# A change to a kernel

A Trainium2 kernel in raw Bass. Each change is traced through the code before it is run; then its result is given, and at the end why.

## The inputs

From the reference program:

~~~python
kernel_name = 'mk_conv_seq_d2_conv_nchw128_r4_f4dc82'
~~~

The reference program's inputs, by name, type and shape:

~~~text
x: float32 [32, 32, 16, 16]
L0_conv_ln1_w: float32 [32]
L0_conv_ln2_w: float32 [32]
L0_conv_dw_w: float32 [16, 1, 3, 3]
L0_conv_dw_b: float32 [16]
L0_conv_qkvl_w: float32 [32, 16, 1, 1]
L0_conv_qkvl_b: float32 [32]
L0_conv_fc1_w: float32 [128, 32, 1, 1]
L0_conv_fc1_b: float32 [128]
L0_conv_pos_w: float32 [128, 1, 3, 3]
L0_conv_pos_b: float32 [128]
L0_conv_fc2_w: float32 [32, 128, 1, 1]
L0_conv_fc2_b: float32 [32]
L1_conv_Wq: float32 [32, 32]
L1_conv_bq: float32 [32]
L1_conv_Wk: float32 [32, 32]
L1_conv_bk: float32 [32]
L1_conv_Wv: float32 [32, 32]
L1_conv_bv: float32 [32]
~~~

## The kernel

This version passes the check below.

~~~python
from contextlib import ExitStack
import concourse.bass as bass
from concourse import mybir
ALU = mybir.AluOpType
ACT = mybir.ActivationFunctionType
F32 = mybir.dt.float32
AX_X = mybir.AxisListType.X
P = 128
C = 32
G = P // C
B = 32
SIDE = 16
NPIX = SIDE * SIDE
HALVES = 2
BH = B // G // HALVES
COLS = BH * NPIX
BANK = 512
NB = COLS // BANK
C2, C4 = C // 2, C // 4
HID = 128
ROW = SIDE + 1
PROWS = (SIDE + 2) * BH + 1
PADDED = PROWS * ROW
INNER = BH * ROW + 1
ROWS = SIDE * BH
PAIRS = BH // 2
CLASSES = 4
POOLED = NPIX // 4
UNITS = BH * G
TILES = HALVES * G
BATCH_ORDER = [0, 2, 1, 3]
LN_EPS = 1e-5
TAPS = [(dy, dx) for dy in (-1, 0, 1) for dx in (-1, 0, 1)]
CENTRE = 4
ATTN_TAP_ORDER = [4, 0, 1, 2, 3, 5, 6, 7, 8]
ATTN_PE_TAPS = 4
ATTN_DVE_TAPS = len(ATTN_TAP_ORDER) - ATTN_PE_TAPS
ATTN_STEPS = NB * ATTN_PE_TAPS
MLP_PE_TAPS = [3, 3, 3, 3, 3, 3, 3, 4]
def mlp_tap_order():
    order, tail = [], []
    for i in range(TILES):
        own = [(i, tap) for tap in range(MLP_PE_TAPS[i], 9)]
        lead = own[:len(own) // 2]
        for j in range(max(len(tail), len(lead))):
            order += tail[j:j + 1] + lead[j:j + 1]
        tail = own[len(own) // 2:]
    return order + tail
TAP_ORDER = mlp_tap_order()
DVE_AT = {"m1": 4, "X0": 31, "keys0": 33, "values0": 35}
TAPS_AFTER_UNIT = [0, 0, 1, 1, 1, 1, 1, 1, 1, 1, 1, 1, 0, 0, 0, 0]
CONV7_AT = (3, 6)
EXP_PARTS = [range(0, 3), range(3, 9), range(9, UNITS)]
AV_LAG = 9
TAPS_DONE = {at: n + 1 for n, at in enumerate(TAP_ORDER)}
def columns(sizes):
    at, out = 0, {}
    for name, n in sizes:
        out[name] = (at, at + n)
        at += n
    return out, at
FIRST_COLS, FIRST_N = columns([("centre", P), ("ident", P), ("mean", P), ("ln1_w", 1), ("ln2_w", 1)])
SECOND_COLS, SECOND_N = columns([
    ("attn_w", 9), ("attn_b", 1), ("qk_w", 2 * G * C4),
    ("qk_brow", 2 * G * C4), ("ones", P), ("pool", CLASSES * P), ("keep", P), ("is_v", 1),
    ("attn_taps", ATTN_PE_TAPS * P),
])
THIRD_COLS, THIRD_N = columns([
    ("fc1_w", G * HID), ("fc1_b", 1), ("mlp_taps", P * 9), ("pos_w", 9), ("pos_b", 1),
    ("fc2_w", C), ("fc2_b", 1), ("wq", P), ("wk", P), ("wv", P), ("bq", 1), ("bk", 1), ("bv", P),
    ("minus_own", G),
])
def build(nc, x_in, first_in, second_in, third_in, out):
    with ExitStack() as ctx:
        def sb(name, shape):
            return ctx.enter_context(nc.sbuf_tensor(name, shape, F32))
        def sem(name):
            return ctx.enter_context(nc.semaphore(name))
        def half_sems(name):
            return [sem(f"{name}{H}") for H in range(HALVES)]
        ps = ctx.enter_context(nc.psum_tensor("ps", [P, 8, BANK], F32))
        x = sb("x", [P, HALVES, COLS])
        first = sb("first", [P, FIRST_N])
        second = sb("second", [P, SECOND_N])
        third = sb("third", [P, THIRD_N])
        padded = sb("padded", [P, HALVES * (1 + G), PADDED])
        acc = sb("acc", [P, TILES, COLS])
        eps_col = sb("eps_col", [P, 1])
        qk_tok = sb("qk_tok", [P, HALVES, PAIRS * CLASSES * 2 * G * C4])
        kf = sb("kf", [P, HALVES, PAIRS, P])
        qf = sb("qf", [P, HALVES, PAIRS, G * C4])
        att = sb("att", [P, HALVES, BH, C4])
        att_max = sb("att_max", [P, HALVES, BH])
        att_sum = sb("att_sum", [P, HALVES, BH])
        att_inv = sb("att_inv", [P, HALVES, BH])
        att_blocks = sb("att_blocks", [P, HALVES, BH, P])
        mix_w = sb("mix_w", [P, HALVES, BH, P])
        res1 = sb("res1", [P, HALVES, COLS])
        skip = sb("skip", [P, HALVES, COLS])
        m = sb("m", [P, HALVES, COLS])
        X = sb("X", [P, HALVES, COLS])
        v_tok = sb("v_tok", [P, HALVES * BH, 2, G, C])
        prob = sb("prob", [P, 2, G, 2, NPIX])
        k_bias = sb("k_bias", [P, G])
        smin = sb("smin", [P, HALVES * UNITS, 2])
        psum_row = sb("psum_row", [P, HALVES * BH, 2, G])
        inv_row = sb("inv_row", [P, HALVES * BH, 2, G])
        y_out = sb("y_out", [P, HALVES * BH, NPIX])
        def attn_acc(H):
            return acc[:, G * H, :]
        def squares(H):
            return acc[:, G * H + 1, :]
        def rstd(H):
            return acc[:, G * H + 2, :]
        def norm_parity(H):
            return acc[:, G * H + 3, :].rearrange("p (k n) -> p k n", k=CLASSES)
        def k_split(H):
            lo = HALVES + G * H
            return padded[:, lo:lo + G, :].rearrange("p n c -> p (n c)")[:, 0:G * COLS].rearrange(
                "p (g c) -> p g c", g=G)
        def c1(name):
            return first[:, FIRST_COLS[name][0]:FIRST_COLS[name][1]]
        def c2(name):
            return second[:, SECOND_COLS[name][0]:SECOND_COLS[name][1]]
        def c3(name):
            return third[:, THIRD_COLS[name][0]:THIRD_COLS[name][1]]
        def big(H):
            return ps[:, 4 * H:4 * H + NB, :]
        def conv_banks(H):
            return ps[:, 4 * H + NB:4 * H + 2 * NB, :]
        def small(H, which):
            return ps[:, 4 * H + NB + which, :]
        def flat(banks):
            return banks.rearrange("p n c -> p (n c)")
        def tap_view(buf, tap, bank=None):
            dy, dx = TAPS[tap]
            off = INNER + dy * BH * ROW + dx
            n = ROWS if bank is None else ROWS // NB
            off += 0 if bank is None else bank * n * ROW
            return padded[:, buf, off:off + n * ROW].rearrange("p (r s) -> p r s", s=ROW)[:, :, 0:SIDE]
        def rows(ap):
            return ap.rearrange("p (r s) -> p r s", s=SIDE)
        def by_batch(ap):
            return ap.rearrange("p (y b s) -> p b y s", b=BH, s=SIDE)
        def score_bank(H, u):
            return u % 3 if H == 0 else (4, 5, 6, 0, 1, 2)[u % 6]
        SCORES_AHEAD = (3, 6)
        def av_bank(H, b):
            return 3 if H == 0 else (7, 3)[b % 2]
        x_loaded = half_sems("x_loaded")
        first_loaded, second_loaded, third_loaded = sem("first_loaded"), sem("second_loaded"), sem("third_loaded")
        eps_set, attn_border_zeroed, kf_zeroed, blocks_zeroed, mlp_border_zeroed = (
            sem("eps_set"), sem("attn_border_zeroed"), sem("kf_zeroed"), sem("blocks_zeroed"),
            sem("mlp_border_zeroed"))
        centred, squared, var_ready, log_ready, rstd_ready, normed = (
            half_sems("centred"), half_sems("squared"), half_sems("var_ready"), half_sems("log_ready"),
            half_sems("rstd_ready"), half_sems("normed"))
        parity_split, qk_proj, qk_gelu, k_pooled, q_pooled, q_scaled = (
            half_sems("parity_split"), half_sems("qk_proj"), half_sems("qk_gelu"), half_sems("k_pooled"),
            half_sems("q_pooled"), half_sems("q_scaled"))
        att_scores, att_exp_in, att_exp, att_placed, att_turned, mix_ready = (
            half_sems("att_scores"), half_sems("att_exp_in"), half_sems("att_exp"), half_sems("att_placed"),
            half_sems("att_turned"), half_sems("mix_ready"))
        attn_conv_pe, attn_gelu, mixed, res1_ready = (
            half_sems("attn_conv_pe"), half_sems("attn_gelu"), half_sems("mixed"), half_sems("res1_ready"))
        attn_sum, skip_ready = half_sems("attn_sum"), half_sems("skip_ready")
        fc1_done, hid_gelu, conv_pe, conv_sum, conv_gelu = (
            sem("fc1_done"), sem("hid_gelu"), sem("conv_pe"), sem("conv_sum"), sem("conv_gelu"))
        fc2_done, X_ready = half_sems("fc2_done"), half_sems("X_ready")
        q_proj, q_ready, k_proj, k_low_ready, k_ready, v_proj, v_ready = (
            half_sems("q_proj"), half_sems("q_ready"), half_sems("k_proj"), half_sems("k_low_ready"),
            half_sems("k_ready"), half_sems("v_proj"), half_sems("v_ready"))
        k_bias_ready = sem("k_bias_ready")
        scores_done, min_ready, exp_done, v_scaled, av_done, y_ready, stored = (
            sem("scores_done"), sem("min_ready"), sem("exp_done"), sem("v_scaled"), sem("av_done"),
            sem("y_ready"), sem("stored"))
        dve_chain = sem("dve_chain")
        block = ctx.enter_context(nc.Block())
        @block.sync
        def _(sp):
            for H in range(HALVES):
                sp.dma_start(x[:, H, :], x_in[:, H * COLS:(H + 1) * COLS]).then_inc(x_loaded[H], 16)
            sp.dma_start(second[:, :], second_in).then_inc(second_loaded, 16)
            sp.dma_start(third[:, :], third_in).then_inc(third_loaded, 16)
            for beta in range(HALVES * BH):
                sp.wait_ge(y_ready, beta + 1)
                sp.dma_start(out[:, beta * NPIX:(beta + 1) * NPIX], y_out[:, beta, :]).then_inc(stored, 16)
            sp.wait_ge(stored, 16 * HALVES * BH)
        @block.gpsimd
        def _(pool):
            def zero_border(lo, hi, zeroed):
                tiles = padded[:, lo:hi, :]
                last_rows = (PROWS - 1 - BH) * ROW
                pool.memset(tiles[:, :, 0:BH * ROW], 0.0).then_inc(zeroed, 1)
                pool.memset(tiles[:, :, last_rows:PADDED], 0.0).then_inc(zeroed, 1)
                pool.memset(tiles[:, :, BH * ROW:last_rows].rearrange("p n (r s) -> p n r s", s=ROW)[:, :, :, 0:1],
                            0.0).then_inc(zeroed, 1)
            pool.memset(eps_col[:, :], LN_EPS).then_inc(eps_set, 1)
            zero_border(0, HALVES, attn_border_zeroed)
            pool.memset(kf[:, :, :, :], 0.0).then_inc(kf_zeroed, 1)
            pool.memset(att_blocks[:, :, :, :], 0.0).then_inc(blocks_zeroed, 1)
            zero_border(HALVES, HALVES + TILES, mlp_border_zeroed)
            pool.wait_ge(third_loaded, 16)
            for H in range(HALVES):
                pool.wait_ge(res1_ready[H], 1)
                pool.tensor_scalar(skip[:, H, :].rearrange("p (b y s) -> p b y s", b=BH, s=SIDE),
                                   by_batch(res1[:, H, :]), c3("fc2_b"), None, ALU.add).then_inc(skip_ready[H], 1)
        @block.tensor
        def _(pe):
            def centre(ln, H, src):
                for n in range(NB):
                    last = pe.matmul(big(H)[:, n, :], c1("centre"), src[:, H, n * BANK:(n + 1) * BANK],
                                     start=True, stop=True)
                last.then_inc(centred[H], 1)
            def variance(ln, H):
                pe.wait_ge(squared[H], ln + 1)
                for n in range(NB):
                    last = pe.matmul(big(H)[:, n, :], c1("mean"), squares(H)[:, n * BANK:(n + 1) * BANK],
                                     start=True, stop=True)
                last.then_inc(var_ready[H], 1)
            def qk(H):
                pe.wait_ge(parity_split[H], 1)
                pe.matmul(small(H, 0), c2("ones")[0:1, :],
                          c2("qk_brow")[0:1, :].unsqueeze(1).to_broadcast([1, PAIRS * CLASSES, 2 * G * C4]),
                          start=True, stop=False)
                for pair in range(PAIRS):
                    for cl in range(CLASSES):
                        at = (pair * CLASSES + cl) * 2 * G * C4
                        last = pe.matmul(small(H, 0)[:, at:at + 2 * G * C4],
                                         norm_parity(H)[:, cl, pair * P:(pair + 1) * P],
                                         c2("qk_w"), start=False, stop=(pair, cl) == (PAIRS - 1, CLASSES - 1))
                last.then_inc(qk_proj[H], 1)
            def attn_conv(H, first_step, last_step):
                pe.wait_ge(normed[H], 1)
                for step in range(first_step, last_step):
                    n, i = step // ATTN_PE_TAPS, step % ATTN_PE_TAPS
                    last = pe.matmul(big(H)[:, n, :], c2("attn_taps")[:, i * P:(i + 1) * P],
                                     tap_view(H, ATTN_TAP_ORDER[i], n), start=i == 0, stop=i == ATTN_PE_TAPS - 1)
                if last_step == ATTN_STEPS:
                    last.then_inc(attn_conv_pe[H], 1)
            def pool_queries(H):
                pe.wait_ge(qk_gelu[H], 1)
                q_cols = qk_tok[:, H, :].rearrange("p (a k w d) -> p a k w d", a=PAIRS, k=CLASSES, w=2)
                for cl in range(CLASSES):
                    last = pe.matmul(small(H, 1)[:, 64:64 + PAIRS * G * C4], c2("pool")[:, cl * P:(cl + 1) * P],
                                     q_cols[:, :, cl, 0, :], start=cl == 0, stop=cl == CLASSES - 1)
                last.then_inc(q_pooled[H], 1)
            def channel_scores(H):
                pe.wait_ge(k_pooled[H], 1)
                pe.wait_ge(q_scaled[H], 1)
                for b in BATCH_ORDER:
                    pair, half = b // 2, b % 2
                    lo = POOLED * half
                    last = pe.matmul(small(H, half)[:, 128 + pair * G * C4:128 + (pair + 1) * G * C4],
                                     kf[lo:lo + POOLED, H, pair, :], qf[lo:lo + POOLED, H, pair, :],
                                     start=True, stop=True)
                last.then_inc(att_scores[H], 1)
            def turn(H):
                pe.wait_ge(att_placed[H], 1)
                for b in range(BH):
                    last = pe.transpose(small(H, 0)[:, b * P:(b + 1) * P], att_blocks[:, H, b, :], c1("ident"))
                last.then_inc(att_turned[H], 1)
            def mix(H):
                pe.wait_ge(mix_ready[H], 1)
                pe.wait_ge(attn_gelu[H], 1)
                for s, b in enumerate(BATCH_ORDER):
                    at = b * NPIX
                    last = pe.matmul(big(H)[:, at // BANK, at % BANK:at % BANK + NPIX], mix_w[:, H, s, :],
                                     by_batch(attn_acc(H))[:, b, :, :], start=True, stop=True)
                last.then_inc(mixed[H], 1)
            def centre2(H):
                pe.wait_ge(res1_ready[H], 1)
                centre(1, H, res1)
            def fc1(i):
                H, g = i // G, i % G
                if g == 0:
                    pe.wait_ge(normed[H], 2)
                else:
                    pe.wait_ge(hid_gelu, i)
                w = c3("fc1_w")[:, g * HID:(g + 1) * HID]
                for n in range(NB):
                    last = pe.matmul(big(H)[:, n, :], w, m[:, H, n * BANK:(n + 1) * BANK], start=True, stop=True)
                last.then_inc(fc1_done, 1)
            def conv(i, banks=range(NB)):
                H, g = i // G, i % G
                pe.wait_ge(hid_gelu, i + 1)
                if g >= 1:
                    pe.wait_ge(conv_sum, TAPS_DONE[i - 1, MLP_PE_TAPS[i - 1]])
                for n in banks:
                    for tap in range(MLP_PE_TAPS[i]):
                        last = pe.matmul(conv_banks(H)[:, n, :], c3("mlp_taps")[:, tap * P:(tap + 1) * P],
                                         tap_view(HALVES + i, tap, n), start=tap == 0,
                                         stop=tap == MLP_PE_TAPS[i] - 1)
                if banks[-1] == NB - 1:
                    last.then_inc(conv_pe, 1)
            def fc2(H):
                pe.wait_ge(conv_gelu, G * (H + 1))
                for n in range(NB):
                    for part in range(2):
                        for g in range(G):
                            i = G * H + g
                            h = padded[:, HALVES + i, INNER:INNER + ROWS * ROW].rearrange(
                                "p (y b s) -> p b y s", b=BH, s=ROW)[:, :, :, 0:SIDE]
                            rhs = (h, by_batch(acc[:, i, :]))[part][:, 2 * n:2 * n + 2, :, :]
                            last = pe.matmul(big(H)[C * g:C * (g + 1), n, :], c3("fc2_w"), rhs,
                                             start=part == 0, stop=part == 1)
                last.then_inc(fc2_done[H], 1)
            def channel_proj(name, done, H, banks):
                for n in range(NB):
                    last = pe.matmul(banks[:, n, :], c3(name), X[:, H, n * BANK:(n + 1) * BANK],
                                     start=True, stop=True)
                last.then_inc(done[H], 1)
            def queries_and_keys(H):
                pe.wait_ge(X_ready[H], 1)
                channel_proj("wq", q_proj, H, big(H))
                channel_proj("wk", k_proj, H, conv_banks(H))
            def values(H):
                if H == 0:
                    pe.wait_ge(q_ready[0], 1)
                else:
                    pe.wait_ge(exp_done, UNITS)
                for b in range(BH):
                    for jt in range(2):
                        at = (2 * b + jt) * P
                        last = pe.matmul(ps[:, at // BANK, at % BANK:at % BANK + P],
                                         X[:, H, at:at + P], c3("wv"),
                                         start=True, stop=True)
                last.then_inc(v_proj[H], 1)
            def scores(H, u):
                b, g = u // G, u % G
                ahead = SCORES_AHEAD[H]
                if u == 0:
                    pe.wait_ge(q_ready[H], 1)
                    pe.wait_ge(k_ready[H], 1)
                    if H == 0:
                        pe.wait_ge(v_ready[0], 1)
                if H == 1 and u == 3:
                    pe.wait_ge(v_ready[1], 1)
                if u >= ahead:
                    pe.wait_ge(exp_done, UNITS * H + u - ahead + 1)
                for jt in range(2):
                    at = b * NPIX + jt * P
                    last = pe.matmul(ps[:, score_bank(H, u), jt * NPIX:(jt + 1) * NPIX],
                                     k_split(H)[:, g, at:at + P], m[:, H, b * NPIX:(b + 1) * NPIX],
                                     start=True, stop=True)
                last.then_inc(scores_done, 1)
            def weighted_values(H, b):
                beta = BH * H + b
                pe.wait_ge(v_scaled, beta + 1)
                if beta > 0 and (H, b) != (1, 0):
                    pe.wait_ge(y_ready, beta if H == 0 else max(BH, beta - 1))
                for jt in range(2):
                    for g in range(G):
                        last = pe.matmul(ps[C * g:C * (g + 1), av_bank(H, b), 0:NPIX], v_tok[:, beta, jt, g, :],
                                         prob[:, beta % 2, g, jt, :], start=jt == 0, stop=jt == 1)
                last.then_inc(av_done, 1)
            pe.wait_ge(first_loaded, 16)
            for H in range(HALVES):
                pe.wait_ge(x_loaded[H], 16)
                centre(0, H, x)
                variance(0, H)
            pe.wait_ge(second_loaded, 16)
            pe.wait_ge(attn_border_zeroed, 3)
            attn_conv(0, 0, 2)
            qk(0)
            attn_conv(0, 2, 4)
            pool_queries(0)
            attn_conv(0, 4, 5)
            pe.wait_ge(kf_zeroed, 1)
            channel_scores(0)
            attn_conv(0, 5, ATTN_STEPS)
            qk(1)
            pe.wait_ge(blocks_zeroed, 1)
            turn(0)
            attn_conv(1, 0, 2)
            pool_queries(1)
            attn_conv(1, 2, 3)
            mix(0)
            attn_conv(1, 3, 6)
            channel_scores(1)
            centre2(0)
            attn_conv(1, 6, ATTN_STEPS)
            variance(1, 0)
            turn(1)
            pe.wait_ge(third_loaded, 16)
            pe.wait_ge(mlp_border_zeroed, 3)
            mix(1)
            fc1(0)
            centre2(1)
            conv(0)
            variance(1, 1)
            fc1(1)
            fc1(2)
            conv(1)
            fc1(3)
            conv(2)
            fc1(4)
            conv(3)
            fc1(5)
            conv(4)
            fc1(6)
            conv(5)
            fc2(0)
            queries_and_keys(0)
            conv(6, range(0, 1))
            values(0)
            conv(6, range(1, NB))
            fc1(7)
            for u in range(UNITS):
                scores(0, u)
                if u == CONV7_AT[0]:
                    conv(7, range(0, 1))
                if u == CONV7_AT[1]:
                    conv(7, range(1, NB))
                if u >= 6 and u % G == 2:
                    weighted_values(0, (u - 6) // G)
            weighted_values(0, BH - 1)
            fc2(1)
            queries_and_keys(1)
            values(1)
            for u in range(UNITS):
                scores(1, u)
                if u >= AV_LAG and (u - AV_LAG) % G == 0:
                    weighted_values(1, (u - AV_LAG) // G)
            for b in range((UNITS - 1 - AV_LAG) // G + 1, BH):
                weighted_values(1, b)
        @block.scalar
        def _(act):
            def square(ln, H):
                act.wait_ge(centred[H], ln + 1)
                act.activation(squares(H), flat(big(H)), ACT.Square).then_inc(squared[H], 1)
            def inverse_root(ln, H):
                act.wait_ge(var_ready[H], ln + 1)
                act.activation(rstd(H), flat(big(H)), ACT.Ln, bias=eps_col[:, :]).then_inc(log_ready[H], 1)
                act.wait_ge(log_ready[H], ln + 1)
                act.activation(rstd(H), rstd(H), ACT.Exp, scale=-0.5).then_inc(rstd_ready[H], 1)
            def split_parities(H):
                act.wait_ge(normed[H], 1)
                whole = padded[:, H, INNER:INNER + ROWS * ROW].rearrange("p (y b s) -> p b y s", b=BH, s=ROW)
                for cl in range(CLASSES):
                    last = act.activation(
                        norm_parity(H)[:, cl, :].rearrange("p (b i j) -> p b i j", b=BH, j=SIDE // 2),
                        whole[:, :, cl // 2::2, cl % 2:SIDE:2], ACT.Copy)
                last.then_inc(parity_split[H], 1)
            def qk_act(H):
                act.wait_ge(qk_proj[H], 1)
                act.activation(qk_tok[:, H, :], small(H, 0), ACT.Gelu).then_inc(qk_gelu[H], 1)
            def scale_queries(H):
                act.wait_ge(q_pooled[H], 1)
                act.activation(qf[:, H, :, :].rearrange("p a d -> p (a d)"),
                               small(H, 1)[:, 64:64 + PAIRS * G * C4], ACT.Copy, scale=1.0 / 9.0
                               ).then_inc(q_scaled[H], 1)
            def channel_exp(H):
                act.wait_ge(att_exp_in[H], 1)
                act.activation(att[:, H, :, :], att[:, H, :, :], ACT.Exp).then_inc(att_exp[H], 1)
            def attn_act(H):
                act.wait_ge(second_loaded, 16)
                act.wait_ge(attn_sum[H], ATTN_DVE_TAPS + 1)
                act.activation(attn_acc(H), attn_acc(H), ACT.Gelu, bias=c2("attn_b")).then_inc(attn_gelu[H], 1)
            def hidden(i):
                act.wait_ge(fc1_done, i + 1)
                act.activation(tap_view(HALVES + i, CENTRE), rows(flat(big(i // G))),
                               ACT.Gelu, bias=c3("fc1_b")).then_inc(hid_gelu, 1)
            def conv_act(i):
                act.wait_ge(conv_sum, TAPS_DONE[i, 8])
                act.activation(acc[:, i, :], acc[:, i, :], ACT.Gelu, bias=c3("pos_b")).then_inc(conv_gelu, 1)
            def queries(H):
                act.wait_ge(q_proj[H], 1)
                act.activation(m[:, H, :], flat(big(H)), ACT.Identity, bias=c3("bq")).then_inc(q_ready[H], 1)
            def high_keys(H):
                act.wait_ge(k_bias_ready, 1)
                act.wait_ge(k_low_ready[H], 1)
                for g in range(2, G):
                    last = act.activation(k_split(H)[:, g, :], flat(conv_banks(H)),
                                          ACT.Identity, scale=c3("minus_own")[:, g:g + 1], bias=k_bias[:, g:g + 1])
                last.then_inc(k_ready[H], 1)
            def pixel_exp(H, units):
                for u in units:
                    b, g = u // G, u % G
                    beta, unit = BH * H + b, UNITS * H + u
                    act.wait_ge(min_ready, unit + 1)
                    if g == 0 and beta >= 2:
                        act.wait_ge(av_done, beta - 1)
                    for jt in range(2):
                        last = act.activation(prob[:, beta % 2, g, jt, :],
                                              ps[:, score_bank(H, u), jt * NPIX:(jt + 1) * NPIX],
                                              ACT.Exp, scale=-1.0, bias=smin[:, unit, jt:jt + 1],
                                              accum_out=psum_row[:, beta, jt, g:g + 1])
                    last.then_inc(exp_done, 1)
            act.dma_start(first[:, :], first_in).then_inc(first_loaded, 16)
            act.preload_act_table_set("natural_log_exp_and_others")
            act.wait_ge(eps_set, 1)
            square(0, 0)
            inverse_root(0, 0)
            square(0, 1)
            split_parities(0)
            inverse_root(0, 1)
            split_parities(1)
            act.preload_act_table_set("gelu_and_others")
            qk_act(0)
            scale_queries(0)
            act.preload_act_table_set("natural_log_exp_and_others")
            channel_exp(0)
            act.preload_act_table_set("gelu_and_others")
            qk_act(1)
            attn_act(0)
            scale_queries(1)
            act.preload_act_table_set("natural_log_exp_and_others")
            channel_exp(1)
            square(1, 0)
            inverse_root(1, 0)
            act.preload_act_table_set("gelu_and_others")
            attn_act(1)
            act.wait_ge(third_loaded, 16)
            hidden(0)
            square(1, 1)
            act.preload_act_table_set("natural_log_exp_and_others")
            inverse_root(1, 1)
            act.preload_act_table_set("gelu_and_others")
            hidden(1)
            hidden(2)
            conv_act(0)
            hidden(3)
            hidden(4)
            conv_act(1)
            hidden(5)
            conv_act(2)
            hidden(6)
            conv_act(3)
            queries(0)
            high_keys(0)
            hidden(7)
            for i, units in enumerate(EXP_PARTS):
                conv_act(G + i)
                act.preload_act_table_set("natural_log_exp_and_others")
                pixel_exp(0, units)
                act.preload_act_table_set("gelu_and_others")
            conv_act(TILES - 1)
            act.preload_act_table_set("natural_log_exp_and_others")
            queries(1)
            high_keys(1)
            pixel_exp(1, range(UNITS))
        @block.vector
        def _(dve):
            count = [0]
            def link(ins):
                count[0] += 1
                ins.then_inc(dve_chain, 1)
                dve.wait_ge(dve_chain, count[0])
            def attn_taps(H, js):
                for j in js:
                    tap = ATTN_TAP_ORDER[ATTN_PE_TAPS + j]
                    w = c2("attn_w")[:, tap:tap + 1]
                    if j == 0:
                        dve.wait_ge(normed[H], 1)
                        dve.tensor_scalar(rows(attn_acc(H)), tap_view(H, tap), w, None, ALU.mult
                                          ).then_inc(attn_sum[H], 1)
                    else:
                        dve.wait_ge(attn_sum[H], j)
                        dve.scalar_tensor_tensor(out=rows(attn_acc(H)), in0=tap_view(H, tap), scalar=w,
                                                 in1=rows(attn_acc(H)), op0=ALU.mult, op1=ALU.add
                                                 ).then_inc(attn_sum[H], 1)
            def add_pe_taps(H):
                dve.wait_ge(attn_conv_pe[H], 1)
                dve.wait_ge(attn_sum[H], ATTN_DVE_TAPS)
                dve.tensor_tensor(attn_acc(H), attn_acc(H), flat(big(H)), ALU.add).then_inc(attn_sum[H], 1)
            def pool_keys(H):
                dve.wait_ge(qk_gelu[H], 1)
                k_cols = qk_tok[:, H, :].rearrange("p (a k w g d) -> p a w g d k", a=PAIRS, k=CLASSES, w=2, g=G)
                for pair in range(PAIRS):
                    ins = dve.tensor_reduce(
                        kf[:, H, pair, :].rearrange("p (g s) -> p g s", g=G)[:, :, C - C4:C],
                        k_cols[:, pair, 1, :, :, :], AX_X, ALU.max)
                ins.then_inc(k_pooled[H], 1)
            def softmax_in(H):
                dve.wait_ge(att_scores[H], 1)
                blocks = conv_banks(H)[:, :, 128:128 + PAIRS * G * C4].rearrange(
                    "p h (a g d) -> p h a g d", a=PAIRS, g=G)
                for g in range(G):
                    ins = dve.tensor_copy(
                        att[C * g:C * (g + 1), H, :, :].rearrange("p (h a) d -> p h a d", h=2),
                        blocks[C * g:C * (g + 1), :, :, g, :])
                link(ins)
                link(dve.tensor_reduce(att_max[:, H, :], att[:, H, :, :], AX_X, ALU.max))
                dve.tensor_tensor(att[:, H, :, :], att[:, H, :, :],
                                  att_max[:, H, :].unsqueeze(2).to_broadcast([P, BH, C4]), ALU.subtract
                                  ).then_inc(att_exp_in[H], 1)
            def softmax_out(H):
                dve.wait_ge(att_exp[H], 1)
                link(dve.tensor_reduce(att_sum[:, H, :], att[:, H, :, :], AX_X, ALU.add))
                link(dve.reciprocal(att_inv[:, H, :], att_sum[:, H, :]))
                link(dve.tensor_scalar(att_inv[:, H, :], att_inv[:, H, :], c2("is_v"), None, ALU.mult))
                for g in range(G):
                    sl = slice(C * g, C * (g + 1))
                    ins = dve.tensor_tensor(att_blocks[sl, H, :, C * (g + 1) - C4:C * (g + 1)], att[sl, H, :, :],
                                            att_inv[sl, H, :].unsqueeze(2).to_broadcast([C, BH, C4]), ALU.mult)
                ins.then_inc(att_placed[H], 1)
            def mix_weights(H):
                dve.wait_ge(att_turned[H], 1)
                dve.tensor_tensor(mix_w[:, H, :, :], small(H, 0).rearrange("p (b c) -> p b c", b=BH),
                                  c2("keep").unsqueeze(1).to_broadcast([P, BH, P]), ALU.add
                                  ).then_inc(mix_ready[H], 1)
            def residual(H):
                dve.wait_ge(mixed[H], 1)
                dve.tensor_tensor(by_batch(res1[:, H, :]),
                                  big(H).rearrange("p n (b y s) -> p (n b) y s", y=SIDE, s=SIDE),
                                  by_batch(x[:, H, :]), ALU.add).then_inc(res1_ready[H], 1)
            def normalise(H):
                dve.wait_ge(rstd_ready[H], 2)
                dve.wait_ge(res1_ready[H], 1)
                dve.scalar_tensor_tensor(out=m[:, H, :], in0=res1[:, H, :], scalar=c1("ln2_w"),
                                         in1=rstd(H), op0=ALU.mult, op1=ALU.mult).then_inc(normed[H], 1)
            def conv_taps(first_step, last_step):
                for i, tap in TAP_ORDER[first_step:last_step]:
                    if tap == MLP_PE_TAPS[i]:
                        dve.wait_ge(conv_pe, i + 1)
                        so_far = flat(conv_banks(i // G))
                    else:
                        dve.wait_ge(conv_sum, TAPS_DONE[i, tap - 1])
                        so_far = acc[:, i, :]
                    dve.scalar_tensor_tensor(out=rows(acc[:, i, :]), in0=tap_view(HALVES + i, tap),
                                             scalar=c3("pos_w")[:, tap:tap + 1], in1=rows(so_far),
                                             op0=ALU.mult, op1=ALU.add).then_inc(conv_sum, 1)
            def finish_block(H):
                dve.wait_ge(fc2_done[H], 1)
                dve.wait_ge(skip_ready[H], 1)
                dve.tensor_tensor(X[:, H, :], flat(big(H)), skip[:, H, :], ALU.add).then_inc(X_ready[H], 1)
            def keys(H):
                dve.wait_ge(k_proj[H], 1)
                for g in range(2):
                    ins = dve.tensor_scalar(k_split(H)[:, g, :], flat(conv_banks(H)),
                                            c3("bk"), c3("minus_own")[:, g:g + 1], ALU.add, ALU.mult)
                ins.then_inc(k_low_ready[H], 1)
            def values(H):
                dve.wait_ge(v_proj[H], 1)
                dve.tensor_tensor(v_tok[:, H * BH:(H + 1) * BH, :, :, :].rearrange("p b j g c -> p (b j) (g c)"),
                                  ps[:, 0:NB, :].rearrange("p n (t c) -> p (n t) c", c=P),
                                  c3("bv").unsqueeze(1).to_broadcast([P, 2 * BH, P]), ALU.add
                                  ).then_inc(v_ready[H], 1)
            def minima(H, u):
                unit = UNITS * H + u
                dve.wait_ge(scores_done, unit + 1)
                dve.tensor_reduce(smin[:, unit, :],
                                  ps[:, score_bank(H, u), :].rearrange("p (t i) -> p t i", t=2),
                                  AX_X, ALU.min).then_inc(min_ready, 1)
            def scale_values(H, b):
                beta = BH * H + b
                dve.wait_ge(exp_done, G * (beta + 1))
                dve.wait_ge(v_ready[H], 1)
                link(dve.reciprocal(inv_row[:, beta, :, :], psum_row[:, beta, :, :]))
                v = v_tok[:, beta, :, :, :].rearrange("p j g c -> p (j g) c")
                dve.tensor_tensor(v, v, inv_row[:, beta, :, :].rearrange("p j g -> p (j g)").unsqueeze(2)
                                  .to_broadcast([P, 2 * G, C]), ALU.mult).then_inc(v_scaled, 1)
            def finish(H, b):
                beta = BH * H + b
                dve.wait_ge(av_done, beta + 1)
                dve.tensor_tensor(y_out[:, beta, :], ps[:, av_bank(H, b), 0:NPIX],
                                  X[:, H, b * NPIX:(b + 1) * NPIX], ALU.add).then_inc(y_ready, 1)
            def normalise_input(H):
                dve.wait_ge(x_loaded[H], 16)
                dve.wait_ge(first_loaded, 16)
                dve.wait_ge(rstd_ready[H], 1)
                dve.scalar_tensor_tensor(out=tap_view(H, CENTRE), in0=rows(x[:, H, :]), scalar=c1("ln1_w"),
                                         in1=rows(rstd(H)), op0=ALU.mult, op1=ALU.mult
                                         ).then_inc(normed[H], 1)
            normalise_input(0)
            dve.wait_ge(second_loaded, 16)
            dve.wait_ge(attn_border_zeroed, 3)
            attn_taps(0, range(0, 2))
            normalise_input(1)
            attn_taps(0, range(2, ATTN_DVE_TAPS))
            dve.wait_ge(kf_zeroed, 1)
            pool_keys(0)
            attn_taps(1, range(0, 1))
            softmax_in(0)
            attn_taps(1, range(1, 2))
            dve.wait_ge(blocks_zeroed, 1)
            softmax_out(0)
            attn_taps(1, range(2, 3))
            mix_weights(0)
            add_pe_taps(0)
            pool_keys(1)
            attn_taps(1, range(3, ATTN_DVE_TAPS))
            residual(0)
            softmax_in(1)
            softmax_out(1)
            add_pe_taps(1)
            mix_weights(1)
            normalise(0)
            residual(1)
            dve.wait_ge(third_loaded, 16)
            dve.wait_ge(mlp_border_zeroed, 3)
            dve.tensor_scalar(k_bias[:, :], c3("minus_own"), c3("bk"), None, ALU.mult).then_inc(k_bias_ready, 1)
            conv_taps(0, DVE_AT["m1"])
            normalise(1)
            conv_taps(DVE_AT["m1"], DVE_AT["X0"])
            finish_block(0)
            conv_taps(DVE_AT["X0"], DVE_AT["keys0"])
            keys(0)
            conv_taps(DVE_AT["keys0"], DVE_AT["values0"])
            values(0)
            at = DVE_AT["values0"]
            for u in range(UNITS):
                minima(0, u)
                if u >= 5 and u % G == 1:
                    scale_values(0, u // G - 1)
                if u >= 8 and u % G == 0:
                    finish(0, u // G - 2)
                conv_taps(at, at + TAPS_AFTER_UNIT[u])
                at += TAPS_AFTER_UNIT[u]
            conv_taps(at, at + 2)
            at += 2
            scale_values(0, BH - 1)
            finish(0, BH - 2)
            conv_taps(at, len(TAP_ORDER))
            finish(0, BH - 1)
            finish_block(1)
            keys(1)
            values(1)
            for u in range(UNITS):
                minima(1, u)
                if u >= 6 and u % G == 2:
                    scale_values(1, (u - 6) // G)
                if u >= 11 and u % G == 3:
                    finish(1, (u - 11) // G)
            scale_values(1, BH - 1)
            finish(1, BH - 2)
            finish(1, BH - 1)
def kernel(x, L0_conv_ln1_w, L0_conv_ln2_w, L0_conv_dw_w, L0_conv_dw_b, L0_conv_qkvl_w, L0_conv_qkvl_b,
           L0_conv_fc1_w, L0_conv_fc1_b, L0_conv_pos_w, L0_conv_pos_b, L0_conv_fc2_w, L0_conv_fc2_b,
           L1_conv_Wq, L1_conv_bq, L1_conv_Wk, L1_conv_bk, L1_conv_Wv, L1_conv_bv):
    import numpy as np
    import concourse.bacc as bacc
    from concourse.bass_utils import run_bass_kernel_spmd
    f = np.float32
    def arr(a):
        return np.asarray(a)
    def tiled(a):
        return np.tile(arr(a).reshape(-1, 1), (G, 1))
    def blocks(w):
        w = arr(w)
        out = np.zeros((P, P), f)
        for g in range(G):
            out[C * g:C * (g + 1), C * g:C * (g + 1)] = w
        return out
    def diagonal(v):
        out = np.zeros((len(v), len(v)), f)
        out[np.arange(len(v)), np.arange(len(v))] = v
        return out
    slot = np.arange(P) % C
    centre = blocks(np.eye(C, dtype=f) - f(1) / f(C))
    ident = np.eye(P, dtype=f)
    mean = blocks(np.full((C, C), f(1) / f(C)))
    side2 = SIDE // 2
    pool = np.zeros((P, CLASSES, P), f)
    for cl in range(CLASSES):
        for half in range(2):
            for i in range(side2):
                for j in range(side2):
                    for a in ((i,) if cl // 2 == 0 else (i - 1, i)):
                        for b in ((j,) if cl % 2 == 0 else (j - 1, j)):
                            if a >= 0 and b >= 0:
                                pool[half * POOLED + a * side2 + b, cl, half * POOLED + i * side2 + j] = 1
    keep = diagonal((slot < C - C4).astype(f))
    is_v = (slot >= C - C4).astype(f).reshape(P, 1)
    minus_own = np.where(np.arange(P)[:, None] // C == np.arange(G)[None, :], f(-1), f(0)).astype(f)
    ones = np.zeros((P, P), f)
    ones[0] = 1
    dw = arr(L0_conv_dw_w).reshape(C2, 9)
    wall = arr(L0_conv_qkvl_w).reshape(4, C4, C2)
    ball = arr(L0_conv_qkvl_b).reshape(4, C4)
    taps = []
    for tap in ATTN_TAP_ORDER[:ATTN_PE_TAPS]:
        w = np.zeros((C, C), f)
        w[:C2, :C2] = diagonal(dw[:, tap])
        if tap == CENTRE:
            w[C2:, C2:C2 + C4] = wall[3].T
            w[C2:, C2 + C4:] = wall[2].T
        taps.append(blocks(w))
    attn_w = np.zeros((C, 9), f)
    attn_w[:C2] = dw
    attn_b = np.concatenate([arr(L0_conv_dw_b), ball[3], ball[2]])
    qk_w = np.zeros((P, 2, G, C4), f)
    qk_brow = np.zeros((P, 2, G, C4), f)
    for g in range(G):
        for which in range(2):
            qk_w[C * g + C2:C * (g + 1), which, g] = wall[which].T
            qk_brow[0, which, g] = ball[which]
    fc1 = arr(L0_conv_fc1_w).reshape(HID, C).T
    fc1_w = np.zeros((P, G, HID), f)
    for g in range(G):
        fc1_w[C * g:C * (g + 1), g] = fc1
    pos = arr(L0_conv_pos_w).reshape(HID, 9)
    def side_by_side(cols, n, **parts):
        out = np.zeros((P, n), f)
        for name, (a, b) in cols.items():
            out[:, a:b] = parts[name].reshape(P, b - a)
        return out
    first = side_by_side(FIRST_COLS, FIRST_N, centre=centre, ident=ident, mean=mean,
                         ln1_w=tiled(L0_conv_ln1_w), ln2_w=tiled(L0_conv_ln2_w))
    second = side_by_side(SECOND_COLS, SECOND_N, attn_taps=np.concatenate(taps, 1), attn_w=np.tile(attn_w, (G, 1)),
                          attn_b=tiled(attn_b), qk_w=qk_w, qk_brow=qk_brow, ones=ones, pool=pool, keep=keep,
                          is_v=is_v)
    third = side_by_side(THIRD_COLS, THIRD_N, fc1_w=fc1_w, fc1_b=arr(L0_conv_fc1_b),
                         mlp_taps=np.concatenate([diagonal(pos[:, t]) for t in range(9)], 1), pos_w=pos,
                         pos_b=arr(L0_conv_pos_b), fc2_w=arr(L0_conv_fc2_w).reshape(C, HID).T,
                         fc2_b=tiled(L0_conv_fc2_b), wq=blocks(arr(L1_conv_Wq).T), wk=blocks(arr(L1_conv_Wk).T),
                         wv=blocks(arr(L1_conv_Wv).T), bq=tiled(L1_conv_bq), bk=tiled(L1_conv_bk),
                         bv=np.broadcast_to(np.tile(arr(L1_conv_bv), G), (P, P)),
                         minus_own=minus_own)
    xs = arr(x).reshape(G, HALVES, BH, C, SIDE, SIDE).transpose(0, 3, 1, 4, 2, 5).reshape(P, HALVES * COLS)
    nc = bacc.Bacc("TRN2", target_bir_lowering=False, num_devices=1)
    arrays = {"x_in": np.ascontiguousarray(xs), "first_in": first, "second_in": second, "third_in": third}
    args = [nc.dram_tensor(n, a.shape, F32, kind="ExternalInput").ap() for n, a in arrays.items()]
    args.append(nc.dram_tensor("y", (P, HALVES * COLS), F32, kind="ExternalOutput").ap())
    build(nc, *args)
    r = run_bass_kernel_spmd(nc, [arrays], core_ids=[0])
    y = np.asarray(r.results[0]["y"]).reshape(G, C, HALVES, BH, SIDE, SIDE)
    return y.transpose(0, 2, 3, 1, 4, 5).reshape(B, C, SIDE, SIDE)
~~~

## The check

Each version is built for the chip and then run in the instruction-level simulator with its race detector on. The run must end, and the outputs must be finite and agree with the reference within bounds. A version can fail by a data race, a semaphore race, a deadlock, NaN or inf, wrong values, a read of memory that it has not written, or a refusal by the build. The simulator fills memory that was never written with NaN and refuses most reads of bytes that still belong to an earlier tile. The race detector takes semaphore waits and drains, with what follows from them, as order. Queue order serves between TensorE's matmuls and transposes, except in the row-tile case below; on another engine it does not order a compute instruction's write after an earlier compute instruction's read, whatever the distance. It also counts as data races, when nothing orders them, two engines on one PSUM bank and 32-partition quadrant, reads included; two matmuls from different row tiles of one tiling mode into one bank and quadrant; and two Pool instructions in which different Q7 cores both read or both write the same 16 partitions, the cores being counted from each operand's start partition. A wait on an engine's compute instruction covers its earlier compute instructions. Most reads of SBUF or PSUM bytes last written under another tensor's name are refused, padding included.

## Change 1, to the kernel above

~~~diff
--- before.py
+++ after.py
@@ -36,7 +36,7 @@
 ATTN_PE_TAPS = 4
 ATTN_DVE_TAPS = len(ATTN_TAP_ORDER) - ATTN_PE_TAPS
 ATTN_STEPS = NB * ATTN_PE_TAPS
-MLP_PE_TAPS = [3, 3, 3, 3, 3, 3, 3, 4]
+MLP_PE_TAPS = [1, 2, 2, 3, 3, 3, 3, 4]
 def mlp_tap_order():
     order, tail = [], []
     for i in range(TILES):
@@ -47,12 +47,13 @@
         tail = own[len(own) // 2:]
     return order + tail
 TAP_ORDER = mlp_tap_order()
-DVE_AT = {"m1": 4, "X0": 31, "keys0": 33, "values0": 35}
+TAPS_DONE = {at: n + 1 for n, at in enumerate(TAP_ORDER)}
+DVE_AT = {"m1": TAPS_DONE[0, 8], "X0": TAPS_DONE[3, 8] + 4, "keys0": TAPS_DONE[3, 8] + 6,
+          "values0": TAPS_DONE[3, 8] + 8}
 TAPS_AFTER_UNIT = [0, 0, 1, 1, 1, 1, 1, 1, 1, 1, 1, 1, 0, 0, 0, 0]
 CONV7_AT = (3, 6)
 EXP_PARTS = [range(0, 3), range(3, 9), range(9, UNITS)]
 AV_LAG = 9
-TAPS_DONE = {at: n + 1 for n, at in enumerate(TAP_ORDER)}
 def columns(sizes):
     at, out = 0, {}
     for name, n in sizes:
~~~

### Trace

1. The diff, in order.
 - `MLP_PE_TAPS` becomes [1, 2, 2, 3, 3, 3, 3, 4]. It alters which taps `conv(i)` sums into `conv_banks(H)`, the DVE taps in `TAP_ORDER`, and every `TAPS_DONE` value waited on through `conv_sum`.
 - `TAPS_DONE` moves above `DVE_AT`, with the same expression.
 - `DVE_AT` is now derived. It places `normalise(1)`, `finish_block(0)`, `keys(0)` and `values(0)` among the taps.
 - `TAPS_AFTER_UNIT`, `CONV7_AT` and `EXP_PARTS` stay.

2. `mlp_tap_order` by hand. Own counts are 8,7,7,6,6,6,6,5; leads are 4,3,3,3,3,3,3,2. Numbering by finished count:
 - 1-4: (0,1)..(0,4).
 - 5-11: (0,5),(1,2),(0,6),(1,3),(0,7),(1,4),(0,8).
 - 12-18: (1,5),(2,2),(1,6),(2,3),(1,7),(2,4),(1,8).
 - 19-25: (2,5),(3,3),(2,6),(3,4),(2,7),(3,5),(2,8).
 - 26-31: (3,6),(4,3),(3,7),(4,4),(3,8),(4,5).
 - 32-37: (4,6),(5,3),(4,7),(5,4),(4,8),(5,5).
 - 38-43: (5,6),(6,3),(5,7),(6,4),(5,8),(6,5).
 - 44-48: (6,6),(7,4),(6,7),(7,5),(6,8); 49-51: (7,6),(7,7),(7,8).
 The total of 51 equals the sum of own counts. Hence m1 = 11, X0 = 34, keys0 = 36, values0 = 38.

3. Does m1 = 11 block `normalise(1)`? The first 11 taps include (1,2), which waits `conv_pe >= 2`. `conv(1)` needs `hid_gelu >= 2` and `conv_sum >= TAPS_DONE[0, 1]` = 1. `hidden(1)` follows `inverse_root(1, 1)`, fed by `variance(1,1)` and `centre2(1)`, which need only `res1_ready[1]`. The first PE wait on `normed[1] >= 2` is `fc1(4)`, after `conv(1)`. No cycle arises here.

4. Are the earlier DVE writes to `acc` ordered? `acc[:, 1]` is `squares(0)`, read by `variance(1, 0)`; the write at tap 6 waits for `conv(1)`, which is later on PE. `acc[:, 2]` is `rstd(0)`, read by `normalise(0)`; its write at tap 13 waits on `conv_pe >= 3`, and PE had waited on `normed[0] >= 2` in `fc1(0)`. Both are ordered. A one-tap group in `conv(0)` has start and stop both true, which is legal.

5. Tap 34 then `finish_block(0)`: `fc2(0)` needs `conv_gelu` 4, and `conv_act(3)` needs `conv_sum` 30. `conv(5)`, ahead of `fc2(0)` on PE, needs `conv_sum` 27. Both counts come before 34. `keys(0)` at 36 and `values(0)` at 38 follow; `conv(6, range(0, 1))` wants TAPS_DONE[5,3] = 33, already reached. `conv_act(4)` wants 36, also reached. The prologue drains.

6. Unit loop, `at` = 38. DVE at u=0 and u=1 adds nothing; u=2 gives 39, u=3 gives 40, u=4 gives 41. ACT runs `conv_act(4)`, `pixel_exp(0, range(0, 3))`, so `exp_done` = 3, then `conv_act(5)`: `act.wait_ge(conv_sum, TAPS_DONE[i, 8])` with TAPS_DONE[5,8] = 42. Is 42 reachable before DVE needs more exponentials?

7. DVE at u=5: `minima(0, 5)` needs `scores_done` 6; `scores(0, 5)` waits `exp_done >= 3`, satisfied. Next, `if u >= 5 and u % G == 1: scale_values(0, u // G - 1)` runs `scale_values(0, 0)`, whose first wait is `dve.wait_ge(exp_done, G * (beta + 1))` = 4. Only after it comes `conv_taps(at, at + TAPS_AFTER_UNIT[u])`, which would bring `conv_sum` from 41 to 42.

8. The fourth `exp_done` increment is unit 3, in `pixel_exp(0, range(3, 9))`, behind `conv_act(5)` on ACT. ACT waits for 42 with 41 posted; DVE waits for 4 with 3 posted. No other engine increments either semaphore. PE stops in `scores(0, 6)`, waiting for `exp_done >= 4`. The cycle is closed.

9. Cross-check of the old constants: 47 taps, TAPS_DONE[5,8] = 38, `at` = 35, and u=4 ends at 38, so `conv_act(5)` was released just before u=5. The new `values0` offset (+8 rather than +9), with the old `TAPS_AFTER_UNIT`, falls one tap short.

10. Remaining place: after the loop 48, then 50, and the last `conv_taps` issues tap 51, so all taps would be issued if that point were reached. No race was found earlier. The forecast is a deadlock between DVE and ACT at unit 5 of half 0, certain on every schedule because it follows from queue order and counts alone.

Verdict before the run: it deadlocks (chance of passing: 2 in 100).

### Result

The version deadlocked.

~~~text
DeadlockException: Deadlock detected!
simulate(): machine quiescent with 26 timeline(s) still parked — deadlock:
  Core 0: DVE waits for ACT, ACT waits for DVE.
  Core 0: DVE is stuck at I-951 (EventSemaphore,
~~~

## Trying a fix

Steps 6 to 9 found it; the message, cut after I-951, names DVE and ACT in mutual wait: likely `exp_done` 4 with 3 posted, `conv_sum` 42 with 41. `values0` must start the unit loop at 39; `X0` and `keys0`, also one lower, gate no missing count.

~~~diff
--- before.py
+++ after.py
@@ -50,5 +50,5 @@
 TAPS_DONE = {at: n + 1 for n, at in enumerate(TAP_ORDER)}
 DVE_AT = {"m1": TAPS_DONE[0, 8], "X0": TAPS_DONE[3, 8] + 4, "keys0": TAPS_DONE[3, 8] + 6,
-          "values0": TAPS_DONE[3, 8] + 8}
+          "values0": TAPS_DONE[3, 8] + 9}
 TAPS_AFTER_UNIT = [0, 0, 1, 1, 1, 1, 1, 1, 1, 1, 1, 1, 0, 0, 0, 0]
 CONV7_AT = (3, 6)
~~~

With `at` = 39, unit 4 ends at 42 and releases `conv_act(5)` before `scale_values(0, 0)`; unit 10 ends at 48 for `conv_act(6)`, and all 51 taps are issued. Tap 39 is (6, 3), now ahead of `values(0)`: its `conv_pe` 7 needs `q_ready[0]`, `hid_gelu` 7 and `conv_sum` 33, none of them behind it. The residual risk is a hidden race in the moved early taps, which the printed waits appear to order. Chance of passing: 94 in 100.

The patched version passed the check.

The run confirms that 39 at the start of the unit loop lets the program end, with no race found; it was not run on a chip. The patch cures the fault. It gives up the earlier place of `values(0)`, now behind tap (6, 3), and keeps the new tap split. One tap added at unit 0 or 1 in `TAPS_AFTER_UNIT` would give the same count by unit 4, so the try's "must start the unit loop at 39" is too strong: what is needed is that `conv_sum` reaches 42 before `scale_values(0, 0)`.

## Why change 1 failed

Each engine meets its waits in the order of its own stream, as the blocks of the code show. So the taps that `conv_act(5)` waits for have to be issued before the first `scale_values(0, 0)`. Before the change, the literal start of the unit loop supplied exactly that count, with no tap to spare. The two waits are real instructions with unreachable counts, so a chip would hang as well; not run there.

The trace in hindsight. The cause was correct, and steps 6 to 8 decided it. All positions in step 2, the totals in step 10 and the old counts in step 9 hold on recount. Two statements are false. Step 1 says that every `TAPS_DONE` value waited on changes, but the `conv_sum` wait of `conv(1)` is 1 before and after, which does not touch the verdict. Step 3 says `variance(1,1)` and `centre2(1)` "need only `res1_ready[1]`"; `variance` also waits `squared[H]` for `ln + 1`, here 2, posted by ACT's `square(1, 1)`. That adds no dependence on `normed[1]` reaching 2, so its conclusion stands. The patched version keeps the same early taps as change 1 and passed with the race detector on, which agrees with the ordering claims of step 4.

To carry over. When taps move between engines or change place among an engine's other work, recompute every interleaved wait in the later loop, among them here the taps posted before each DVE wait that needs exponentials, directly as in `scale_values` or through another engine as in `minima`, against the count that the `conv_act` ahead of those exponentials on ACT needs.
